# A change to a kernel

A Trainium2 kernel in raw Bass. Each change is traced through the code before it is run; then its result is given, and at the end why.

## The inputs

From the reference program:

~~~python
kernel_name = 'mk_flamingo_gated_d2_seqx_r8_9c915e'
~~~

The reference program's inputs, by name, type and shape:

~~~text
x: float32 [16, 64, 512]
ctx_4096: float32 [16, 64, 512]
mask_BxSxS2_ff1: float32 [16, 64, 64]
g_xattn: float32 [2]
g_ffn: float32 [2]
L0_xattn_Wq: float32 [64, 64]
L0_xattn_bq: float32 [64]
L0_xattn_Wk: float32 [64, 64]
L0_xattn_bk: float32 [64]
L0_xattn_Wv: float32 [64, 64]
L0_xattn_bv: float32 [64]
L0_xattn_Wo: float32 [64, 64]
L0_xattn_bo: float32 [64]
L0_ffn_gate: float32 [8, 16]
L0_ffn_kernel: float32 [512, 512]
L0_ffn_bias: float32 [512]
L0_ffn_lora_A: float32 [16, 32, 512]
L0_ffn_lora_B: float32 [16, 512, 32]
L0_ffn_lora_A_shared: float32 [32, 512]
L0_ffn_lora_B_shared: float32 [512, 32]
L1_xattn_wq: float32 [512, 4096]
L1_xattn_wk: float32 [512, 1024]
L1_xattn_wv: float32 [512, 1024]
L1_xattn_wo: float32 [4096, 512]
L1_ffn_router_w: float32 [4, 512]
L1_ffn_A: float32 [4, 16, 512]
L1_ffn_B: float32 [4, 512, 16]
~~~

## The kernel

This version passes the check below. Parts that the changes do not touch are left out, as marked.

~~~python
from contextlib import ExitStack
import numpy as np
import concourse.bass as bass
from concourse import mybir
F32 = mybir.dt.float32
F32R = mybir.dt.float32r
ALU = mybir.AluOpType
ACT = mybir.ActivationFunctionType
AX_X = mybir.AxisListType.X
P = 128
BATCH, SEQ, D = 16, 64, 512
PAIRS = BATCH * SEQ // P
# ... lines 13 to 24 stand in the diff
HALF = P // RANK
GROUPS, GH, DK = 8, 4, 128
MASKED = -1e9
HUGE = 3e38
EXPERTS, ERANK = 4, 16
MID = EXPERTS * ERANK
LORA_SCALE = 4.0
ds = bass.ds
def after(eng, sem, value):
    if not isinstance(value, int) or value > 0:
        eng.wait_ge(sem, value)
def three_passes(pe, out, weights, moving, k_steps, part=None):
    last = None
    for k in part or range(k_steps):
        wh, wl = weights(k)
        mh, ml = moving(k)
        for n, (w, m) in enumerate(((wl, mh), (wh, ml), (wh, mh))):
            last = pe.matmul(out, w, m, start=(k == 0 and n == 0), stop=(k == k_steps - 1 and n == 2))
    return last
class Pool:
    def __init__(self, nc, ctx, stage):
        self.nc, self.ctx, self.stage = nc, ctx, stage
    def sb(self, name, shape, dt=F32):
        return self.ctx.enter_context(self.nc.sbuf_tensor(f"{self.stage}_{name}", shape, dt))
    def ps(self, name, shape):
        return self.ctx.enter_context(self.nc.psum_tensor(f"{self.stage}_{name}", shape, F32))
    def sem(self, name):
        return self.ctx.enter_context(self.nc.semaphore(f"{self.stage}_{name}"))
class RowNorm:
# ... lines 54 to 59 left out
    def moments_of(self, dve, src, turn):
# ... lines 61 to 68 left out
        dve.tensor_scalar(self.moments[:, 1:2], self.moments[:, 1:2], EPS, None, ALU.add).then_inc(self.steps, 1)
# ... lines 70 to 72 left out
    def root(self, pool, turn):
        pool.wait_ge(self.steps, self.STEPS * turn + 5)
        pool.tensor_tensor(self.rstd[:], self.moments[:, 1:2], self.power[:], ALU.pow).then_inc(self.rooted, 1)
    def apply(self, dve, out, src, turn):
        dve.wait_ge(self.rooted, turn + 2)
        dve.tensor_scalar(out, src, self.moments[:, 0:1], self.rstd[:], ALU.subtract, ALU.mult)\
           .then_inc(self.applied, 1)
def tile_of(x, t):
    return x[:, ds(t, 1), :].rearrange("p o d -> p (o d)")
def layer_0_attention(nc, a, x_all, ident, gates, k_dram, v_dram, ffn):
    with ExitStack() as ctx:
        al = Pool(nc, ctx, "a")
        ctx_t = al.sb("ctx_t", [P, 2, D])
        big = ffn.lora[:].rearrange("p (k h) n -> p k (h n)", k=KT)
        ctxTh = al.sb("ctxTh", [P, KT, PAIRS * P], F32R)
        ctxTl = al.sb("ctxTl", [P, KT, PAIRS * P], F32R)
        wvh = al.sb("wvh", [P, KT, GROUPS * DK], F32R)
# ... lines 90 to 134 stand in the diff
                eng.tensor_tensor(ctxTl[:, k], big[:, k], ctxTh[:, k].bitcast(F32), ALU.subtract).then_inc(done, 1)
        wk_view = a["wk"].rearrange("(k p) n -> p k n", p=P)
        x_view = a["x"].rearrange("(t p) d -> p t d", p=P)
        ctx_view = a["ctx"].rearrange("(t p) d -> p t d", p=P)
        block = ctx.enter_context(nc.Block())
        @block.sync
        def _(sp):
            def load_wk(g):
                after(sp, s["wlo"], g)
                sp.dma_start(land[:], wk_view[:, :, ds(g * DK, DK)]).then_inc(s["wk_in"], 16)
            def load_ctx(p):
                if not isinstance(p, int) or p >= 2:
                    sp.wait_ge(s["l0v"], p - 1)
# ... lines 148 to 150 left out
            def store(g):
# ... lines 152 to 154 left out
                sp.wait_ge(s["v1_ev"], g + 1)
                sp.dma_start(v_dram[:, :, ds(g, 1), :].rearrange("g p o n -> p g (o n)"),
                             vrow[:].rearrange("p h n -> p (h n)").rearrange("p (g n) -> p g n", n=DK))\
                  .then_inc(s["v_st"], 16)
            sp.dma_start(x_all[:, 0], x_view[:, 0]).then_inc(s["x0_in"], 16)
# ... lines 160 to 163 left out
            sp.dma_start(x_all[:, 1], x_view[:, 1]).then_inc(s["x1_in"], 16)
            for k in range(KT):
                sp.wait_ge(s["ctx_lo_a" if k < KT // 2 else "ctx_lo_b"], k % (KT // 2) + 1)
                sp.dma_start(big[:, k], a["wv"][k * P:k * P + P, :]).then_inc(wv_in[k], 16)
            sp.dma_start(x_all[:, 2:], x_view[:, 2:]).then_inc(s["x_in"], 16)
# ... lines 169 to 171 left out
            sp.wait_ge(s["wv_lo"], KT)
# ... lines 173 to 179 left out
            sp.wait_ge(s["k_st"], 16 * GROUPS)
            sp.wait_ge(s["v_st"], 16 * GROUPS)
        @block.scalar
        def _(act):
            act.wait_ge(s["zeroed"], 1)
# ... lines 185 to 191 stand in the diff
            def split_wk(g):
                act.wait_ge(s["wk_in"], 16 * g + 16)
                after(act, s["k1"], g)
                act.activation(wh[:], land[:], ACT.Copy).then_inc(s["whi"], 1)
            def take_tile(p):
                after(act, s["v1"], p)
# ... lines 198 to 256 stand in the diff
            act.wait_ge(s["ctx_lo_a"], KT // 2)
            act.wait_ge(s["ctx_lo_b"], KT // 2)
            take_tile(0)
            act.wait_ge(s["tab_in"], TABLES)
            act.activation(gates[:], gates[:], ACT.Tanh).then_inc(s["gate"], 1)
# ... lines 262 to 268 stand in the diff
            body(0, before=False)
# ... lines 270 to 280 stand in the diff
            pool.memset(kpad[:], 0.0).then_inc(s["zeroed"], 1)
# ... lines 282 to 287 stand in the diff
                pool.tensor_tensor(wl[:], land[:], wh[:].bitcast(F32), ALU.subtract).then_inc(s["wlo"], 1)
            def rotate_k(p, h):
                if isinstance(p, int) and p == 0 and h == 0:
                    pool.wait_ge(s["tab_in"], TABLES)
                pool.wait_ge(s["ksw"], 4 * p + 2 * h + 2)
                kv = ksw[:, h].rearrange("p (b q) -> p b q", q=SEQ)
                pool.tensor_tensor(kv, kv, sink[:].rearrange("p (o q) -> p o q", o=1)
                                   .broadcast_to([P, D // SEQ, SEQ]), ALU.mult).then_inc(s["kt2"], 1)
                pool.wait_ge(s["kt2"], 2 * p + h + 1)
                pool.wait_ge(s["kcos"], 2 * p + h + 1)
                pool.tensor_tensor(krot[:, h], krot[:, h], ksw[:, h], ALU.add).then_inc(s["kready"], 1)
            def x_update(p):
# ... lines 300 to 325 stand in the diff
            body(0, before=False)
            with pool.Fori(1, PAIRS - 1) as p:
                body(p)
            body(PAIRS - 1, more=False)
            x_update(PAIRS - 1)
        @block.vector
        def _(dve):
            def k_cos(p, h):
# ... lines 334 to 503 stand in the diff
        self.lora = al.sb("lora", [P, 2 * LORA_CHUNKS, D])
        self.lora_a, self.lora_b = self.lora[:, 0:LORA_CHUNKS], self.lora[:, LORA_CHUNKS:]
        self.a_all = al.sb("a_all", [P, KT, PAIRS, 2 * RANK])
        self.gcol = al.sb("gcol", [P, LORA_CHUNKS, PAIRS])
# ... lines 508 to 511 left out
    def mix_gates(self, dve):
        dve.wait_ge(self.loaded, 16 * self.LOADS)
        for c in range(LORA_CHUNKS):
            dve.tensor_tensor(self.mix[:, c], self.gcol[:, c].rearrange("p (b o) -> p b o", o=1)
                              .broadcast_to([P, PAIRS, RANK]),
                              self.eye_r[:].rearrange("p (o r) -> p o r", o=1).broadcast_to([P, PAIRS, RANK]),
                              ALU.mult).then_inc(self.mixed, 1)
    def effective_a(self, pe, bank, k):
        if k == 0:
            pe.wait_ge(self.mixed, LORA_CHUNKS)
        after(pe, self.a_ev, max(k - 1, 0))
        for c in range(LORA_CHUNKS):
            last = pe.matmul(bank, self.lora_a[:, c, k * P:k * P + P], self.mix[:, c].rearrange("p b r -> p (b r)"),
                             start=(c == 0), stop=(c == LORA_CHUNKS - 1))
        last.then_inc(self.a, 1)
# ... lines 527 to 537 left out
def layer_0_ffn(nc, a, x_all, ident, gates, xTh, xTl, ffn, att):
    with ExitStack() as ctx:
        al = Pool(nc, ctx, "f")
# ... lines 541 to 544 left out
        xn, xn2 = al.sb("xn", [P, D]), al.sb("xn2", [P, D])
# ... lines 546 to 653 left out
        def _(pe):
            def effective_b(h):
                for c in range(LORA_CHUNKS):
                    last = pe.matmul(out_ps[:, h], mix[:, c, h * HALF:h * HALF + HALF].rearrange("p b r -> p (b r)"),
                                     lora_b[:, c], start=(c == 0), stop=(c == LORA_CHUNKS - 1))
                last.then_inc(s["eff"], 1)
            def transpose(p):
                pe.wait_ge(norm1.applied, p + 1)
                after(pe, s["t1_ev"], p)
                for k in range(KT):
                    last = pe.transpose(t1_ps[:, k], xn[:, k * P:k * P + P], ident[:])
                last.then_inc(s["t1"], 1)
# ... lines 666 to 728 left out
        self.xn = al.sb("xn", [P, 2, D])
        self.xnT = al.sb("xnT", [P, 2, KT, P])
        self.mid = al.sb("mid", [P, PAIRS, MID + EXPERTS])
        self.norm = RowNorm(al, "norm")
# ... lines 733 to 736 left out
        for half in (slice(0, MID), slice(MID, 2 * MID)):
# ... lines 738 to 748 left out
    def apply(self, dve, x_all, t):
        after(dve, self.t, t - 1)
        self.norm.apply(dve, self.xn[:, t % 2], x_all[:, t], t)
    def transpose(self, pe, ident, t_ps, t):
        if 0 <= t < PAIRS:
            pe.wait_ge(self.norm.applied, t + 1)
            after(pe, self.t_ev, t)
            for k in range(KT):
                last = pe.transpose(t_ps[:, k], self.xn[:, t % 2, k * P:k * P + P], ident[:])
            last.then_inc(self.t, 1)
# ... lines 759 to 782 left out
        self.kT = al.sb("kT", [P, PAIRS * P])
        self.vr = al.sb("vr", [P, PAIRS, DK])
        self.s = {n: al.sem(n) for n in ("tab_in", "mask_in", "wq_in", "wo_in", "k_in", "v_in", "wq_hi", "wq_lo", "q")}
# ... lines 786 to 810 left out
        h, half = i % GH, i // GH
# ... lines 812 to 818 left out
    def wq_low(self, pool, g, part=None):
# ... lines 820 to 823 left out
def layer_1_attention(nc, a, x_all, gates, ident, xTh, xTl, att, experts):
    with ExitStack() as ctx:
        al = Pool(nc, ctx, "g")
        cosq, sinq, cap, wqh, wql = att.cosq, att.sinq, att.cap, att.wqh, att.wql
        wo_land, kT, vr = att.wo_land, att.kT, att.vr
        woh, wol = al.sb("woh", [P, GH, D], F32R), al.sb("wol", [P, GH, D], F32R)
        qT = al.sb("qT", [P, BATCH, GH, SEQ])
        qcos, qsw = al.sb("qcos", [P, 2, D]), al.sb("qsw", [P, 2, D])
        S = al.sb("S", [P, PAIRS, 2, P])
        smax, ssum, srec = (al.sb(n, [P, PAIRS, 4]) for n in ("smax", "ssum", "srec"))
        PT = al.sb("PT", [P, PAIRS, 2 * P])
        oh, ol = al.sb("oh", [P, 2, GH, 2, SEQ], F32R), al.sb("ol", [P, 2, GH, 2, SEQ], F32R)
        a_ps = att.a_ps
        s_ps = [al.ps("s_ps0", [P, D]), al.ps("s_ps1", [P, D])]
        o_ps = [al.ps(f"o_ps{b}", [P, GH, SEQ]) for b in range(2)]
# ... lines 839 to 852 left out
        def bank(kind, i, first=False):
# ... lines 854 to 889 left out
            def exp(g, c):
                act.wait_ge(s["sub"], CH * g + c + 1)
                t = S[:, 2 * c:2 * c + 2]
                act.activation(t, t, ACT.Exp).then_inc(s["expd"], 1)
# ... lines 894 to 991 left out
        def _(dve):
# ... lines 993 to 1006 left out
            def rotate(g, i):
# ... lines 1008 to 1012 left out
                h, half = i % GH, i // GH
                dve.tensor_tensor(qT[:, half * 8:half * 8 + 8, h, :], qcos[:, i % 2].rearrange(per_seq, q=SEQ),
                                  qsw[:, i % 2].rearrange(per_seq, q=SEQ), ALU.add).then_inc(s["qrot"], 1)
            def rows(t, c):
                return t[:, 2 * c:2 * c + 2].rearrange("p t n -> p (t n)").rearrange("p (n o) -> p n o", o=1)\
                    .broadcast_to([P, 8, SEQ])
            def chunk(c):
                return S[:, 2 * c:2 * c + 2].rearrange("p t h n -> p (t h n)").rearrange("p (n k) -> p n k", k=SEQ)
            def stat(t, c):
                return t[:, 2 * c:2 * c + 2].rearrange("p t n -> p (t n)")
            def group(g, q=True):
                def limit(c):
                    dve.wait_ge(s["score"], CH * g + c + 1)
                    for t in range(2):
                        last = dve.tensor_tensor(
# ... lines 1028 to 1031 left out
                def less_max(c):
                    dve.wait_ge(s["cap"], CH * g + c + 1)
                    dve.tensor_reduce(stat(smax, c), chunk(c), AX_X, ALU.max).then_inc(s["mx"], 1)
                    dve.wait_ge(s["mx"], CH * g + c + 1)
                    dve.tensor_tensor(chunk(c), chunk(c), rows(smax, c), ALU.subtract).then_inc(s["sub"], 1)
                def normalise(c):
                    dve.wait_ge(s["expd"], CH * g + c + 1)
                    dve.tensor_reduce(stat(ssum, c), chunk(c), AX_X, ALU.add).then_inc(s["ssum"], 1)
                    dve.wait_ge(s["ssum"], CH * g + c + 1)
                    dve.reciprocal(stat(srec, c), stat(ssum, c)).then_inc(s["srec"], 1)
                    dve.wait_ge(s["srec"], CH * g + c + 1)
                    dve.tensor_tensor(chunk(c), chunk(c), rows(srec, c), ALU.mult).then_inc(s["norm"], 1)
# ... lines 1044 to 1048 left out
                def add(g, t):
# ... lines 1050 to 1114 left out
        def _(pe):
# ... lines 1116 to 1129 left out
            def project_q(g, i, first=False):
                if i == 0:
                    pe.wait_ge(s["wq_lo"], KT * g + KT)
                if not first:
                    wait_bank(g - 1, "q", i)
                elif i >= 2:
                    pe.wait_ge(s["qcos"], i - 1)
                att.q_tile(pe, bank("q", i, first)[:], i, xTh, xTl)
            def group(g, q=True):
                pe.wait_ge(s["k_in"], 16 * g + 16)
                for c in range(CH):
                    if c % 2 == 0:
                        pe.wait_ge(s["qrot"], QT * g + GH * (1 + c // 2))
                    if c < 2:
                        after(pe, s["pt"], PAIRS * g)
                    else:
                        pe.wait_ge(s["cap"], CH * g + c - 1)
                    for t in range(2):
                        for h in range(2):
# ... lines 1149 to 1157 stand in the diff
                    after(pe, s["olo"], 2 * (PAIRS * g + t))
                    for b in range(2):
                        r = slice(b * SEQ, b * SEQ + SEQ)
                        last = pe.matmul(o_ps[b][:].rearrange("p h q -> p (h q)"), vr[r, t, :], PT[r, t, :],
                                         start=True, stop=True)
                    last.then_inc(s["av"], 1)
                parts = (wqh, wql) if not q else (woh, wol)
                def project_out(g, t, kind="out", parts=(woh, wol)):
# ... lines 1166 to 1172 left out
                def transpose(t):
                    pe.wait_ge(s["norm"], CH * g + t // 2 + 1)
                    if t >= 2:
                        pe.wait_ge(s["pt"], PAIRS * g + t - 1)
                    for h in range(2):
                        last = pe.transpose(s_ps[t % 2][:, h * P:h * P + P], S[:, t, h], ident[:])
                    last.then_inc(s["t"], 1)
# ... lines 1180 to 1213 left out
def layer_1_ffn(nc, a, x_all, ident, gates, experts, out):
    with ExitStack() as ctx:
        al = Pool(nc, ctx, "h")
# ... lines 1217 to 1249 left out
        def _(dve):
# ... lines 1251 to 1281 left out
            def low(t):
                dve.wait_ge(s["m_hi"], t + 1)
                rows = parts[MID:, t % 2]
# ... lines 1285 to 1298 left out
        def _(pe):
# ... lines 1300 to 1305 left out
            for t in range(PAIRS):
                pe.wait_ge(s["weighed"], t + 1)
                after(pe, s["m_lo"], t - 1)
                pe.transpose(t_ps[t % 2][:], weighed[:, t].rearrange("p c m -> p (c m)"), ident[:]).then_inc(s["mt"], 1)
# ... lines 1310 to 1312 left out
def flamingo_gated(nc, a, out):
    k_dram = nc.dram_tensor("k_scratch", (GROUPS, P, PAIRS * P), F32, kind="Internal").ap()
    v_dram = nc.dram_tensor("v_scratch", (GROUPS, P, PAIRS, DK), F32, kind="Internal").ap()
    with ExitStack() as ctx:
        al = Pool(nc, ctx, "all")
        x_all = al.sb("x_all", [P, PAIRS, D])
        ident = al.sb("ident", [P, P])
        gates = al.sb("gates", [P, 4])
        ffn = FfnInputs(Pool(nc, ctx, "ffn"))
        layer_0_attention(nc, a, x_all, ident, gates, k_dram, v_dram, ffn)
        al = Pool(nc, ctx, "att")
        xTh = al.sb("xTh", [P, KT, PAIRS * P], F32R)
        xTl = al.sb("xTl", [P, KT, PAIRS * P], F32R)
        att = AttentionInputs(al, k_dram, v_dram)
        layer_0_ffn(nc, a, x_all, ident, gates, xTh, xTl, ffn, att)
        experts = Experts(Pool(nc, ctx, "exp"))
        layer_1_attention(nc, a, x_all, gates, ident, xTh, xTl, att, experts)
        layer_1_ffn(nc, a, x_all, ident, gates, experts, out)
def rotary_tables(scale):
    freq = 1.0 / np.float32(10000.0) ** (np.arange(0, DK, 2, dtype=np.float32) / np.float32(DK))
    angle = (np.arange(SEQ, dtype=np.float32)[:, None] * freq[None, :]).T.astype(np.float64)
    cos, sin = np.cos(angle) * scale, np.sin(angle) * scale
# ... lines 1335 to 1344 stand in the diff
    lower = np.arange(EXPERTS)[None, :] < np.arange(EXPERTS)[:, None]
    c["first"] = np.tile(lower.astype(np.float32).reshape(1, -1), (P, 1))
    return c
def kernel(**inputs):
    import concourse.bacc as bacc
    from concourse.bass_utils import run_bass_kernel_spmd
    i = {k: np.asarray(v) for k, v in inputs.items()}
    rows = BATCH * SEQ
    arrays = {
        "x": i["x"].reshape(rows, D),
        "ctx": i["ctx_4096"].reshape(rows, D),
# ... lines 1356 to 1380 left out
~~~

## The check

Each version is built for the chip and then run in the instruction-level simulator with its race detector on. The run must end, and the outputs must be finite and agree with the reference within bounds. A version can fail by a data race, a semaphore race, a deadlock, NaN or inf, wrong values, a read of memory that it has not written, or a refusal by the build. The simulator fills memory that was never written with NaN and refuses most reads of bytes that still belong to an earlier tile.

## Change 1, to the kernel above

~~~diff
--- before.py
+++ after.py
@@ -13,12 +13,15 @@
 KT = D // P
 EPS = 1e-5
 WIN, PAD, HD0 = 16, 8, 8
-ROWS0 = P // HD0
-PADDED = PAD + D + WIN - PAD - 1
-STRIP = 2 * ROWS0
+STRIP = 32
 STRIPS = P // STRIP
-BURSTS = WIN // STRIPS
-TAP_ORDER = [8 * half + 2 * strip + odd for half in range(2) for odd in range(2) for strip in range(STRIPS)]
+QUAD = STRIP // HD0
+STRETCH = 32
+STRETCHES = D // STRETCH
+PER_HALF = STRETCHES // 2
+SPAN = STRETCH + WIN - 1
+PITCH = 64
+PADDED = D - STRETCH + PITCH
 LORAS, RANK = 16, 32
 LORA_CHUNKS = LORAS * RANK // P
 INNER = 2 * RANK + 1
@@ -90,45 +93,44 @@
         wvl = al.sb("wvl", [P, KT, GROUPS * DK], F32R)
         w_diag = al.sb("w_diag", [P, 4, P])
         bias = al.sb("bias", [P, 4])
-        pick = al.sb("pick", [P, 2, STRIP])
+        head, qbias = al.sb("head", [P, QUAD]), al.sb("qbias", [P, QUAD])
+        band = al.sb("band", [P, SPAN])
         cosk, sink = al.sb("cosk", [P, SEQ]), al.sb("sink", [P, SEQ])
         gbo = al.sb("gbo", [P, 1])
         xn = al.sb("xn", [P, D])
         norm = RowNorm(al, "norm")
+        qx = al.sb("qx", [P, STRETCHES, QUAD, STRETCH])
         kpad, vpad = al.sb("kpad", [P, PADDED]), al.sb("vpad", [P, PADDED])
-        prod = al.sb("prod", [P, 2 * STRIPS, D])
-        sT = al.sb("sT", [P, 2, D])
-        probs = al.sb("probs", [P, 4, WIN, ROWS0])
-        smax, ssum, srec = (al.sb(n, [P, 4, ROWS0]) for n in ("smax", "ssum", "srec"))
-        rep = al.sb("rep", [P, 4, 4, P])
-        ev = al.sb("ev", [P, 4, D])
-        evs = al.sb("evs", [P, 4, D])
-        evq = al.sb("evq", [P, 2, D])
+        S = al.sb("S", [P, 2, STRIPS, PER_HALF, PITCH])
+        smax, ssum, srec = (al.sb(n, [P, STRIPS * PER_HALF]) for n in ("smax", "ssum", "srec"))
+        PT = al.sb("PT", [P, PER_HALF // 2, STRIPS, P])
+        vT = al.sb("vT", [P, 2, PER_HALF // 2, P])
+        att = al.sb("att", [P, 2, 2, PER_HALF // 2, STRETCH])
         otmp = al.sb("otmp", [P, D])
         land = al.sb("land", [P, KT, DK])
         wh, wl = al.sb("wh", [P, KT, DK], F32R), al.sb("wl", [P, KT, DK], F32R)
         tokh, tokl = al.sb("tokh", [P, KT, P], F32R), al.sb("tokl", [P, KT, P], F32R)
         ksw, krot = al.sb("ksw", [P, 2, D]), al.sb("krot", [P, 2, D])
         vrow = al.sb("vrow", [P, 2, D])
-        q_ps, k_ps = al.ps("q_ps", [P, D]), al.ps("k_ps", [P, D])
-        s_ps = al.ps("s_ps", [P, 2, D])
-        e_ps = [al.ps("e_ps0", [P, D]), al.ps("e_ps1", [P, D])]
-        e_ps = [s_ps[:, 0], s_ps[:, 1], e_ps[0][:], e_ps[1][:]]
+        s_ps = al.ps("s_ps", [P, STRIPS, D])
+        o_ps = al.ps("o_ps", [P, 2, D])
         kv_ps = [al.ps("kv_ps0", [P, D]), al.ps("kv_ps1", [P, D])]
         eff_ps = [bank[:, 0:PAIRS * RANK] for bank in kv_ps]
-        po = k_ps
+        q_ps, k_ps, v_ps = o_ps[:, 1], o_ps[:, 0], o_ps[:, 0]
         s = {n: al.sem(n) for n in (
             "x0_in", "x1_in", "x_in", "ctx_in", "small_in", "wk_in", "zeroed", "tab_in", "gate", "ctx_hi", "ctx_lo_a", "ctx_lo_b",
-            "wv_hi", "wv_lo",
-            "l0q", "l0k", "l0v", "k_ev", "v_ev", "prod", "score", "sT_ev", "sc", "mx", "sub", "expd",
-            "ssum", "srec", "norm", "rep", "e", "ev", "pair", "quad", "pick_in", "osum", "o_ev", "x_add",
+            "wv_hi", "wv_lo", "mask_in", "qbias",
+            "l0q", "l0k", "l0v", "q_ev", "k_ev", "v_ev", "score", "limited", "mx", "sub", "expd",
+            "ssum", "srec", "norm", "pt", "pt_ev", "vt", "vt_ev", "pv", "part", "att", "osum", "o_ev", "x_add",
             "whi", "wlo", "tok", "k0", "k1", "v0", "v1", "ksw", "kcos", "kt2", "kready", "v0_ev", "v1_ev",
             "k_st", "v_st")}
         ctxT_in = [al.sem(f"ctxT_in{k}") for k in range(KT)]
         wv_in = [al.sem(f"wv_in{k}") for k in range(KT)]
         SMALL = 16 * 4
         TABLES = 16 * 4
-        QUADS = WIN // 4
+        BANKS = PER_HALF // 2
+        def first_of(b):
+            return b // 2 * 4 + b % 2
         def ctx_low(eng, chunks, done):
             for k in chunks:
                 eng.wait_ge(s["ctx_hi"], k + 1)
@@ -185,7 +187,8 @@
             for h in (0, 64):
                 act.dma_start(w_diag[h:h + 64, :, h:h + 64], a["W4"].rearrange("c (n o) -> c n o", n=4)).then_inc(s["small_in"], 16)
                 act.dma_start(bias[h:h + 64, :], a["b4"]).then_inc(s["small_in"], 16)
-            act.dma_start(pick[:].rearrange("p o c -> p (o c)"), a["pick"]).then_inc(s["pick_in"], 16)
+            act.dma_start(head[:], a["head"]).then_inc(s["mask_in"], 16)
+            act.dma_start(band[:], a["band"]).then_inc(s["mask_in"], 16)
             for tensor, view in ((ident[:], a["ident"]), (cosk[:], a["cosk"]), (sink[:], a["sink"]),
                                  (gates[:], a["g4"].partition_broadcast(P))):
                 act.dma_start(tensor, view).then_inc(s["tab_in"], 16)
@@ -198,59 +201,78 @@
                 cols = ds(p * P, P)
                 act.activation(tokh[:], ctxTh[:, :, cols].bitcast(F32), ACT.Copy)
                 act.activation(tokl[:], ctxTl[:, :, cols].bitcast(F32), ACT.Copy).then_inc(s["tok"], 1)
+            def q_evacuate(p):
+                act.wait_ge(s["l0q"], p + 1)
+                for h in range(QUAD):
+                    last = act.activation(qx[:, :, h], q_ps.rearrange("p (i t) -> p i t", t=STRETCH), ACT.Identity,
+                                          bias=qbias[:, h:h + 1], scale=head[:, h:h + 1])
+                last.then_inc(s["q_ev"], 1)
             def k_evacuate(p):
                 act.wait_ge(s["l0k"], p + 1)
-                after(act, s["prod"], WIN * p)
-                act.activation(kpad[:, PAD:PAD + D], k_ps[:], ACT.Identity, bias=bias[:, 1:2]).then_inc(s["k_ev"], 1)
-            def out_evacuate(p):
-                act.wait_ge(s["osum"], QUADS * p + QUADS)
+                act.activation(kpad[:, PAD:PAD + D], k_ps, ACT.Identity, bias=bias[:, 1:2]).then_inc(s["k_ev"], 1)
+            def v_evacuate(p):
+                act.wait_ge(s["l0v"], p + 1)
+                after(act, s["vt"], 2 * p)
+                act.activation(vpad[:, PAD:PAD + D], v_ps, ACT.Identity, bias=bias[:, 2:3]).then_inc(s["v_ev"], 1)
+            def out_evacuate(p, bank):
+                act.wait_ge(s["osum"], p + 1)
                 after(act, s["x_add"], p)
-                act.activation(otmp[:], po[:], ACT.Identity, bias=gbo[:], scale=gates[:, 0:1]).then_inc(s["o_ev"], 1)
+                act.activation(otmp[:], bank, ACT.Identity, bias=gbo[:], scale=gates[:, 0:1]).then_inc(s["o_ev"], 1)
+            def exp(p, h):
+                act.wait_ge(s["sub"], 2 * p + h + 1)
+                taps = S[:, h, :, :, 0:SPAN].rearrange("p g i k -> p (g i) k")
+                act.activation(taps, taps, ACT.Exp, scale=float(HD0) ** -0.5).then_inc(s["expd"], 1)
+            def keep_turned(p, h):
+                for b in range(BANKS):
+                    act.wait_ge(s["pt"], BANKS * (2 * p + h) + b + 1)
+                    act.activation(PT[:, b].rearrange("p g n -> p (g n)"), s_ps[:, b], ACT.Copy).then_inc(s["pt_ev"], 1)
+            def keep_values(p, h):
+                act.wait_ge(s["vt"], 2 * p + h + 1)
+                act.activation(vT[:, h].rearrange("p i n -> p (i n)"), o_ps[:, 1], ACT.Copy).then_inc(s["vt_ev"], 1)
             def swap_k(p, h):
                 act.wait_ge(s["kcos"], 2 * p + h + 1)
                 after(act, s["kready"], 2 * p)
-                act.activation(ksw[0:64, h], kv_ps[1 - h][64:128, :], ACT.Copy).then_inc(s["ksw"], 1)
-                act.activation(ksw[64:128, h], kv_ps[1 - h][0:64, :], ACT.Copy).then_inc(s["ksw"], 1)
-            def v_evacuate(p):
-                act.wait_ge(s["l0v"], p + 1)
-                after(act, s["ev"], WIN * p)
-                act.activation(vpad[:, PAD:PAD + D], kv_ps[0][:], ACT.Identity, bias=bias[:, 2:3]).then_inc(s["v_ev"], 1)
+                act.activation(ksw[0:64, h], kv_ps[h][64:128, :], ACT.Copy).then_inc(s["ksw"], 1)
+                act.activation(ksw[64:128, h], kv_ps[h][0:64, :], ACT.Copy).then_inc(s["ksw"], 1)
+            def row_evacuate(p, h):
+                act.wait_ge(s[f"v{h}"], p + 1)
+                if h == 0:
+                    after(act, s["v_st"], 16 * p)
+                act.activation(vrow[:, h], kv_ps[h][:], ACT.Copy).then_inc(s[f"v{h}_ev"], 1)
             def body(p, more=True, before=True):
                 if before:
-                    split_wk(p)
-                    v_evacuate(p)
-                for h in range(2):
-                    act.wait_ge(s["score"], BURSTS * p + 2 * h + 2)
-                    after(act, s["sc"], p)
-                    act.activation(sT[:, h], s_ps[:, h], ACT.Copy).then_inc(s["sT_ev"], 1)
-                    if h == 0:
-                        swap_k(p, 0)
+                    row_evacuate(p - 1, 1)
+                    take_tile(p)
+                v_evacuate(p)
                 if before:
-                    out_evacuate(p - 1)
-                act.wait_ge(s["sub"], p + 1)
-                act.activation(probs[:], probs[:], ACT.Exp, scale=float(HD0) ** -0.5).then_inc(s["expd"], 1)
+                    keep_turned(p - 1, 1)
+                exp(p, 0)
+                keep_values(p, 0)
+                swap_k(p, 0)
                 swap_k(p, 1)
-                act.wait_ge(s["v0"], p + 1)
-                after(act, s["v_st"], 16 * p)
-                act.activation(vrow[:, 0], kv_ps[1][:], ACT.Copy).then_inc(s["v0_ev"], 1)
-                act.wait_ge(s["norm"], p + 1)
-                for w in range(WIN):
-                    after(act, s["e"], WIN * p + max(w - 3, 0))
-                    act.activation(rep[:, w % 4].rearrange("p t (h c) -> p t h c", c=HD0),
-                                   probs[:, :, w, :].rearrange("p t (h o) -> p t h o", o=1)
-                                   .broadcast_to([P, 4, ROWS0, HD0]), ACT.Copy).then_inc(s["rep"], 1)
-                    if w == 2 and more:
-                        k_evacuate(p + 1)
-                    if w == 11:
-                        act.wait_ge(s["v1"], p + 1)
-                        act.activation(vrow[:, 1], kv_ps[0][:], ACT.Copy).then_inc(s["v1_ev"], 1)
-                    if w == 13 and more:
-                        take_tile(p + 1)
+                if more:
+                    split_wk(p + 1)
+                if before:
+                    out_evacuate(p - 1, o_ps[:, 0])
+                if more:
+                    q_evacuate(p + 1)
+                exp(p, 1)
+                keep_turned(p, 0)
+                if more:
+                    k_evacuate(p + 1)
+                keep_values(p, 1)
+                row_evacuate(p, 0)
             act.wait_ge(s["small_in"], SMALL)
+            act.wait_ge(s["mask_in"], 32)
+            for h in range(QUAD):
+                last = act.activation(qbias[:, h:h + 1], head[:, h:h + 1], ACT.Copy, scale=bias[:, 0:1])
+            last.then_inc(s["qbias"], 1)
+            act.wait_ge(s["qbias"], 1)
             for k in range(KT):
                 act.wait_ge(ctxT_in[k], 16)
                 act.activation(ctxTh[:, k], big[:, k], ACT.Copy).then_inc(s["ctx_hi"], 1)
                 if k == 1:
+                    q_evacuate(0)
                     act.wait_ge(s["zeroed"], 3)
                     k_evacuate(0)
             split_wk(0)
@@ -262,7 +284,6 @@
             act.wait_ge(s["gate"], 1)
             act.activation(gbo[:], bias[:, 3:4], ACT.Copy, scale=gates[:, 0:1]).then_inc(s["gate"], 1)
             act.wait_ge(s["gate"], 2)
-            v_evacuate(0)
             for k in range(KT):
                 act.wait_ge(wv_in[k], 16)
                 act.activation(wvh[:, k], big[:, k], ACT.Copy).then_inc(s["wv_hi"], 1)
@@ -270,11 +291,13 @@
             with act.Fori(1, PAIRS - 1) as p:
                 body(p)
             body(PAIRS - 1, more=False)
+            row_evacuate(PAIRS - 1, 1)
             ffn.keep_a(act, eff_ps[0], 0)
+            keep_turned(PAIRS - 1, 1)
             ffn.keep_a(act, eff_ps[1], 1)
-            out_evacuate(PAIRS - 1)
             ffn.keep_a(act, eff_ps[0], 2)
             ffn.keep_a(act, eff_ps[1], 3)
+            out_evacuate(PAIRS - 1, s_ps[:, 0])
         @block.gpsimd
         def _(pool):
             pool.memset(w_diag[:], 0.0).then_inc(s["zeroed"], 1)
@@ -282,6 +305,7 @@
             pool.memset(vpad[:], 0.0).then_inc(s["zeroed"], 1)
             norm.start(pool)
             norm.root(pool, 0)
+            pool.memset(S[:], 0.0).then_inc(s["zeroed"], 1)
             def split_wk(g):
                 pool.wait_ge(s["whi"], g + 1)
                 after(pool, s["k1"], g)
@@ -300,26 +324,17 @@
                 pool.wait_ge(s["o_ev"], p + 1)
                 xp = tile_of(x_all, p)
                 pool.tensor_tensor(xp, xp, otmp[:], ALU.add).then_inc(s["x_add"], 1)
-            def sum_two(p, j):
-                pool.wait_ge(s["ev"], WIN * p + 2 * j + 2)
-                after(pool, s["quad"], QUADS * p + max(j // 2 - 1, 0))
-                pool.tensor_tensor(evs[:, j % 4], ev[:, 2 * j % 4], ev[:, (2 * j + 1) % 4], ALU.add)\
-                    .then_inc(s["pair"], 1)
             def body(p, more=True, before=True):
-                if before:
-                    split_wk(p)
-                    sum_two(p - 1, WIN // 2 - 1)
-                    if more:
-                        norm.root(pool, p + 1)
+                if more:
+                    norm.root(pool, p + 1)
                 rotate_k(p, 0)
+                rotate_k(p, 1)
+                if more:
+                    split_wk(p + 1)
                 if before:
                     x_update(p - 1)
-                rotate_k(p, 1)
-                for j in range(WIN // 2 - 1 if more else WIN // 2):
-                    sum_two(p, j)
             ctx_low(pool, range(KT // 2, KT), s["ctx_lo_b"])
             split_wk(0)
-            norm.root(pool, 1)
             for k in range(KT):
                 pool.wait_ge(s["wv_hi"], k + 1)
                 pool.tensor_tensor(wvl[:, k], big[:, k], wvh[:, k].bitcast(F32), ALU.subtract).then_inc(s["wv_lo"], 1)
@@ -334,170 +349,200 @@
                 dve.wait_ge(s[f"k{h}"], p + 1)
                 after(dve, s["k_st"], 16 * p)
                 dve.tensor_tensor(krot[:, h].rearrange("p (b q) -> p b q", q=SEQ),
-                                  kv_ps[1 - h][:].rearrange("p (b q) -> p b q", q=SEQ),
+                                  kv_ps[h][:].rearrange("p (b q) -> p b q", q=SEQ),
                                   cosk[:].rearrange("p (o q) -> p o q", o=1).broadcast_to([P, D // SEQ, SEQ]),
                                   ALU.mult).then_inc(s["kcos"], 1)
-            def weigh_v(p, w):
-                dve.wait_ge(s["e"], WIN * p + w + 1)
-                if w % 2 == 0:
-                    after(dve, s["pair"], 8 * p + max(w // 2 - 1, 0))
-                dve.tensor_tensor(ev[:, w % 4], e_ps[w % 4], vpad[:, w:w + D], ALU.mult).then_inc(s["ev"], 1)
-            def sum_four(p, m):
-                dve.wait_ge(s["pair"], 8 * p + 2 * m + 2)
-                after(dve, s["osum"], QUADS * p + max(m - 1, 0))
-                dve.tensor_tensor(evq[:, m % 2], evs[:, 2 * m % 4], evs[:, (2 * m + 1) % 4], ALU.add)\
-                   .then_inc(s["quad"], 1)
+            def rows(stat):
+                return stat[:].rearrange("p (n o) -> p n o", o=1).broadcast_to([P, STRIPS * PER_HALF, SPAN])
+            def taps_of(h):
+                return S[:, h, :, :, 0:SPAN].rearrange("p g i k -> p (g i) k")
+            def less_max(p, h):
+                n = 2 * p + h
+                taps = taps_of(h)
+                dve.wait_ge(s["score"], n + 1)
+                dve.tensor_tensor(taps, s_ps[:].rearrange("p g (i k) -> p (g i) k", k=PITCH)[:, :, 0:SPAN],
+                                  band[:].rearrange("p (o k) -> p o k", o=1).broadcast_to([P, STRIPS * PER_HALF, SPAN]),
+                                  ALU.min).then_inc(s["limited"], 1)
+                dve.wait_ge(s["limited"], n + 1)
+                dve.tensor_reduce(smax[:], taps, AX_X, ALU.max).then_inc(s["mx"], 1)
+                dve.wait_ge(s["mx"], n + 1)
+                dve.tensor_tensor(taps, taps, rows(smax), ALU.subtract).then_inc(s["sub"], 1)
+            def normalise(p, h):
+                n = 2 * p + h
+                taps = taps_of(h)
+                dve.wait_ge(s["expd"], n + 1)
+                dve.tensor_reduce(ssum[:], taps, AX_X, ALU.add).then_inc(s["ssum"], 1)
+                dve.wait_ge(s["ssum"], n + 1)
+                dve.reciprocal(srec[:], ssum[:]).then_inc(s["srec"], 1)
+                dve.wait_ge(s["srec"], n + 1)
+                dve.tensor_tensor(taps, taps, rows(srec), ALU.mult).then_inc(s["norm"], 1)
+            def gather(p, h):
+                n = 2 * p + h
+                dve.wait_ge(s["pv"], n + 1)
+                out = att[:, h].rearrange("p e i t -> p (e i) t")
+                heads = o_ps[:].rearrange("p e (i h t) -> p (e i) h t", h=QUAD, t=STRETCH)
+                dve.tensor_scalar(out, heads[:, :, 0], head[:, 0:1], None, ALU.mult).then_inc(s["part"], 1)
+                for q in range(1, QUAD):
+                    dve.wait_ge(s["part"], (QUAD - 1) * n + q)
+                    dve.scalar_tensor_tensor(out, heads[:, :, q], head[:, q:q + 1], out, ALU.mult, ALU.add)\
+                       .then_inc(s["part" if q < QUAD - 1 else "att"], 1)
             def body(p, more=True, before=True):
-                dve.wait_ge(s["l0q"], p + 1)
-                dve.wait_ge(s["k_ev"], p + 1)
-                for n, w in enumerate(TAP_ORDER):
-                    if n % STRIPS == 0:
-                        after(dve, s["score"], BURSTS * p + n // STRIPS - 1)
-                    dve.scalar_tensor_tensor(prod[:, n % (2 * STRIPS)], q_ps[:], bias[:, 0:1], kpad[:, w:w + D],
-                                             ALU.add, ALU.mult).then_inc(s["prod"], 1)
-                    if n in (1, 3) and before:
-                        weigh_v(p - 1, WIN - 2 + n // 2)
-                    if n == 6 and before:
-                        sum_four(p - 1, QUADS - 1)
-                    if n == 4 and not more:
-                        ffn.mix_gates(dve)
-                    if n == 8 and more:
-                        norm.moments_of(dve, tile_of(x_all, p + 1), p + 1)
-                    if n == 12 and more:
-                        norm.apply(dve, xn[:], tile_of(x_all, p + 1), p + 1)
-                    if n == 10:
-                        if not before:
-                            dve.wait_ge(s["tab_in"], TABLES)
-                        k_cos(p, 0)
-                scores = s_ps[:].rearrange("p h n -> p (h n)").rearrange("p (t w r) -> p t w r", t=4, w=WIN)
-                dve.wait_ge(s["sc"], p + 1)
-                dve.tensor_reduce(smax[:], scores.rearrange("p t w r -> p t r w"), AX_X, ALU.max).then_inc(s["mx"], 1)
-                dve.wait_ge(s["mx"], p + 1)
-                after(dve, s["rep"], WIN * p)
-                def by_row(stat):
-                    return stat[:].rearrange("p t (o r) -> p t o r", o=1).broadcast_to([P, 4, WIN, ROWS0])
-                dve.tensor_tensor(probs[:], scores, by_row(smax), ALU.subtract).then_inc(s["sub"], 1)
+                if before:
+                    gather(p - 1, 0)
+                less_max(p, 0)
+                if not before:
+                    dve.wait_ge(s["tab_in"], TABLES)
+                if more:
+                    norm.moments_of(dve, tile_of(x_all, p + 1), p + 1)
+                k_cos(p, 0)
+                if more:
+                    dve.wait_ge(s["l0q"], p + 1)
+                    norm.apply(dve, xn[:], tile_of(x_all, p + 1), p + 1)
+                normalise(p, 0)
                 k_cos(p, 1)
-                dve.wait_ge(s["expd"], p + 1)
-                dve.tensor_reduce(ssum[:], probs[:].rearrange("p t w r -> p t r w"), AX_X, ALU.add).then_inc(s["ssum"], 1)
-                dve.wait_ge(s["ssum"], p + 1)
-                dve.reciprocal(srec[:], ssum[:]).then_inc(s["srec"], 1)
-                dve.wait_ge(s["srec"], p + 1)
-                dve.tensor_tensor(probs[:], probs[:], by_row(srec), ALU.mult).then_inc(s["norm"], 1)
-                dve.wait_ge(s["v_ev"], p + 1)
-                for w in range(WIN - 2 if more else WIN):
-                    weigh_v(p, w)
-                    if w in (6, 10, 13):
-                        sum_four(p, (w - 5) // 4)
+                if before:
+                    gather(p - 1, 1)
+                less_max(p, 1)
+                if not more:
+                    ffn.mix_gates(dve)
+                normalise(p, 1)
             dve.wait_ge(s["x0_in"], 16)
             norm.moments_of(dve, x_all[:, 0], 0)
             norm.apply(dve, xn[:], x_all[:, 0], 0)
             ctx_low(dve, range(KT // 2), s["ctx_lo_a"])
-            dve.wait_ge(s["small_in"], SMALL)
+            dve.wait_ge(s["mask_in"], 32)
+            dve.wait_ge(s["zeroed"], 4)
             dve.wait_ge(s["x1_in"], 16)
             body(0, before=False)
             dve.wait_ge(s["x_in"], 16)
             with dve.Fori(1, PAIRS - 1) as p:
                 body(p)
             body(PAIRS - 1, more=False)
-            sum_four(PAIRS - 1, QUADS - 1)
+            gather(PAIRS - 1, 0)
+            gather(PAIRS - 1, 1)
         @block.tensor
         def _(pe):
-            def k_proj(h):
-                return three_passes(pe, kv_ps[1 - h][:], lambda k: (wh[:, k], wl[:, k]),
-                                    lambda k: (ctxTh[:, k, h * D:h * D + D], ctxTl[:, k, h * D:h * D + D]), KT)
-            def v_proj(h, part=None):
-                return three_passes(pe, kv_ps[1 - h][:], lambda k: (tokh[:, k], tokl[:, k]),
-                                    lambda k: (wvh[:, k, h * D:h * D + D], wvl[:, k, h * D:h * D + D]), KT, part)
-            def q_and_k(p):
+            def k_proj(p, h):
+                if h == 0:
+                    pe.wait_ge(s["wlo"], p + 1)
+                    after(pe, s["v0_ev"], p)
+                else:
+                    after(pe, s["v1_ev"], p)
+                three_passes(pe, kv_ps[h][:], lambda k: (wh[:, k], wl[:, k]),
+                             lambda k: (ctxTh[:, k, h * D:h * D + D], ctxTl[:, k, h * D:h * D + D]), KT).then_inc(s[f"k{h}"], 1)
+            def v_proj(p, h):
+                if h == 0:
+                    pe.wait_ge(s["tok"], p + 1)
+                pe.wait_ge(s["kcos"], 2 * p + h + 1)
+                pe.wait_ge(s["ksw"], 4 * p + 2 * h + 2)
+                three_passes(pe, kv_ps[h][:], lambda k: (tokh[:, k], tokl[:, k]),
+                             lambda k: (wvh[:, k, h * D:h * D + D], wvl[:, k, h * D:h * D + D]), KT).then_inc(s[f"v{h}"], 1)
+            def project_q(p):
                 pe.wait_ge(norm.applied, p + 1)
-                pe.matmul(q_ps[:], w_diag[:, 0], xn[:], start=True, stop=True).then_inc(s["l0q"], 1)
+                pe.matmul(q_ps, w_diag[:, 0], xn[:], start=True, stop=True).then_inc(s["l0q"], 1)
+            def project_k(p):
                 pe.wait_ge(s["ctx_in"], 16 * p + 16)
-                if not isinstance(p, int) or p >= 2:
-                    pe.wait_ge(s["o_ev"], p - 1)
-                pe.matmul(k_ps[:], w_diag[:, 1], tile_of(ctx_t, p % 2), start=True, stop=True).then_inc(s["l0k"], 1)
-            def out_sum(p, j):
-                pe.wait_ge(s["quad"], QUADS * p + j + 1)
-                pe.matmul(po[:], w_diag[:, 3], evq[:, j % 2], start=(j == 0), stop=(j == QUADS - 1))\
-                    .then_inc(s["osum"], 1)
+                pe.matmul(k_ps, w_diag[:, 1], tile_of(ctx_t, p % 2), start=True, stop=True).then_inc(s["l0k"], 1)
+            def project_v(p):
+                pe.matmul(v_ps, w_diag[:, 2], tile_of(ctx_t, p % 2), start=True, stop=True).then_inc(s["l0v"], 1)
+            def project_out(p, bank):
+                pe.wait_ge(s["att"], 2 * p + 2)
+                for h in range(2):
+                    last = pe.matmul(bank[:, h * (D // 2):(h + 1) * (D // 2)], w_diag[:, 3],
+                                     att[:, h].rearrange("p e (n c) t -> p n e (c t)", c=2), start=True, stop=True)
+                last.then_inc(s["osum"], 1)
+            def score(p, h):
+                for slot in range(PER_HALF):
+                    n = h * PER_HALF + first_of(slot // 2) + slot % 2 * 2
+                    for g in range(STRIPS):
+                        r = slice(g * STRIP, g * STRIP + STRIP)
+                        last = pe.matmul(s_ps[:, g, slot * PITCH:slot * PITCH + SPAN], qx[r, n].rearrange("p h t -> p (h t)"),
+                                         kpad[r, n * STRETCH:n * STRETCH + SPAN], start=True, stop=True)
+                last.then_inc(s["score"], 1)
+            def turn(p, h):
+                pe.wait_ge(s["norm"], 2 * p + h + 1)
+                for b in range(BANKS):
+                    for g in range(STRIPS):
+                        last = pe.transpose(s_ps[:, b, g * P:g * P + P],
+                                            S[:, h, g, 2 * b:2 * b + 2].rearrange("p i k -> p (i k)"), ident[:])
+                    last.then_inc(s["pt"], 1)
+            def turn_values(p, h):
+                for b in range(BANKS):
+                    n = (h * PER_HALF + first_of(b)) * STRETCH
+                    last = pe.transpose(o_ps[:, 1, b * P:b * P + P], vpad[:, n:n + P], ident[:])
+                last.then_inc(s["vt"], 1)
+            def attend(p, h):
+                n = 2 * p + h
+                pe.wait_ge(s["vt_ev"], n + 1)
+                for b in range(BANKS):
+                    pe.wait_ge(s["pt_ev"], BANKS * n + b + 1)
+                    for g in range(STRIPS):
+                        c = slice(g * STRIP, g * STRIP + STRIP)
+                        for e in range(2):
+                            r = slice(e * PITCH, e * PITCH + SPAN)
+                            last = pe.matmul(o_ps[c, e, b * P:b * P + P], vT[r, h, b, c], PT[r, b, g], start=True, stop=True)
+                last.then_inc(s["pv"], 1)
             def body(p, more=True, before=True):
-                after(pe, s["v1_ev"], p)
-                pe.matmul(kv_ps[0][:], w_diag[:, 2], tile_of(ctx_t, p % 2), start=True, stop=True).then_inc(s["l0v"], 1)
+                pe.wait_ge(s["q_ev"], p + 1)
+                pe.wait_ge(s["k_ev"], p + 1)
+                after(pe, s["pt_ev"], BANKS * (2 * p - 1))
+                score(p, 0)
+                after(pe, s["att"], 2 * p - 1)
+                project_v(p)
+                if not before:
+                    pe.wait_ge(s["ctx_lo_a"], KT // 2)
+                    pe.wait_ge(s["ctx_lo_b"], KT // 2)
+                k_proj(p, 0)
+                pe.wait_ge(s["limited"], 2 * p + 1)
                 if before:
-                    pe.wait_ge(s["ev"], WIN * p - 2)
+                    turn(p - 1, 1)
+                else:
+                    pe.wait_ge(s["tab_in"], TABLES)
+                pe.wait_ge(s["v_ev"], p + 1)
+                turn_values(p, 0)
+                k_proj(p, 1)
                 if before:
-                    out_sum(p - 1, 2)
-                for burst in range(BURSTS):
-                    half, odd = divmod(burst, 2)
-                    pe.wait_ge(s["prod"], WIN * p + STRIPS * (burst + 1))
-                    for strip in range(STRIPS):
-                        last = pe.matmul(s_ps[strip * STRIP:strip * STRIP + STRIP, half], pick[:, odd],
-                                         prod[:, STRIPS * (burst % 2) + strip], start=(odd == 0), stop=(odd == 1))
-                    last.then_inc(s["score"], 1)
-                    if burst == (0 if before else 1):
-                        pe.wait_ge(s["wlo"], p + 1)
-                        after(pe, s["v0_ev"], p)
-                        if not before:
-                            pe.wait_ge(s["ctx_lo_a"], KT // 2)
-                            pe.wait_ge(s["ctx_lo_b"], KT // 2)
-                        k_proj(0).then_inc(s["k0"], 1)
-                    if burst == 1 and before:
-                        out_sum(p - 1, QUADS - 1)
-                    if burst == 2:
-                        pe.wait_ge(s["v_ev"], p + 1)
-                        k_proj(1).then_inc(s["k1"], 1)
+                    attend(p - 1, 1)
+                after(pe, s["pt_ev"], BANKS * (2 * p))
+                score(p, 1)
+                if before:
+                    pe.wait_ge(s["att"], 2 * p)
+                    project_out(p - 1, o_ps[:, 0])
+                pe.wait_ge(s["vt_ev"], 2 * p + 1)
+                if more:
+                    project_q(p + 1)
                 if not before:
-                    pe.wait_ge(s["tab_in"], TABLES)
-                pe.wait_ge(s["sT_ev"], 2 * p + 2)
-                for t in range(4):
-                    for h in range(2):
-                        c = (2 * (t % 2) + h) * P
-                        last = pe.transpose(s_ps[:, t // 2, c:c + P], sT[:, h, t * P:t * P + P], ident[:])
-                last.then_inc(s["sc"], 1)
-                pe.wait_ge(s["ksw"], 4 * p + 2)
-                pe.wait_ge(s["kcos"], 2 * p + 1)
-                pe.wait_ge(s["tok"], p + 1)
-                if isinstance(p, int) and p == 0:
                     pe.wait_ge(s["wv_lo"], KT)
-                v_proj(0).then_inc(s["v0"], 1)
+                v_proj(p, 0)
+                pe.wait_ge(s["limited"], 2 * p + 2)
+                turn(p, 0)
+                if before:
+                    pe.wait_ge(s["o_ev"], p)
                 if more:
-                    q_and_k(p + 1)
-                pe.wait_ge(s["ksw"], 4 * p + 4)
-                pe.wait_ge(s["kcos"], 2 * p + 2)
-                v_proj(1, [0])
-                for w in range(WIN):
-                    pe.wait_ge(s["rep"], WIN * p + w + 1)
-                    after(pe, s["ev"], WIN * p + max(w - 3, 0))
-                    for t in range(4):
-                        last = pe.transpose(e_ps[w % 4][:, t * P:t * P + P], rep[:, w % 4, t], ident[:])
-                    last.then_inc(s["e"], 1)
-                    if w in (2, 5, 8):
-                        k = (w + 1) // 3
-                        last = v_proj(1, [k])
-                        if k == KT - 1:
-                            last.then_inc(s["v1"], 1)
-                    if w == 10:
-                        if more:
-                            pe.wait_ge(s["k_ev"], p + 2)
-                        elif before:
-                            pe.wait_ge(s["o_ev"], p)
-                        out_sum(p, 0)
-                    if w == 13:
-                        out_sum(p, 1)
+                    project_k(p + 1)
+                    pe.wait_ge(s["q_ev"], p + 2)
+                turn_values(p, 1)
+                v_proj(p, 1)
+                if more:
+                    pe.wait_ge(s["k_ev"], p + 2)
+                attend(p, 0)
             pe.wait_ge(s["small_in"], SMALL)
-            q_and_k(0)
-            pe.wait_ge(s["pick_in"], 16)
+            project_q(0)
+            project_k(0)
             body(0, before=False)
             with pe.Fori(1, PAIRS - 1) as p:
                 body(p)
             body(PAIRS - 1, more=False)
+            pe.wait_ge(s["v0_ev"], PAIRS)
+            ffn.effective_a(pe, eff_ps[0], 0)
+            turn(PAIRS - 1, 1)
             pe.wait_ge(s["v1_ev"], PAIRS)
-            ffn.effective_a(pe, eff_ps[0], 0)
-            out_sum(PAIRS - 1, 2)
             ffn.effective_a(pe, eff_ps[1], 1)
-            out_sum(PAIRS - 1, QUADS - 1)
+            pe.wait_ge(s["att"], 2 * PAIRS - 1)
+            attend(PAIRS - 1, 1)
             ffn.effective_a(pe, eff_ps[0], 2)
             ffn.effective_a(pe, eff_ps[1], 3)
+            project_out(PAIRS - 1, s_ps[:, 0])
 class FfnInputs:
     LOADS = 5
     def __init__(self, al):
@@ -1149,9 +1194,10 @@
                             for b in range(2):
                                 n = 4 * c + 2 * t + b
                                 col = ((2 * t + h) * 2 + b) * SEQ
-                                last = pe.matmul(s_ps[c % 2][:, col:col + SEQ],
-                                                 qT[:, n, 2 * h:2 * h + 2, :].rearrange("p h q -> p (h q)"),
-                                                 kT[:, n * SEQ:n * SEQ + SEQ], start=True, stop=True)
+                                for side in range(2):
+                                    last = pe.matmul(s_ps[c % 2][side * SEQ:side * SEQ + SEQ, col:col + SEQ],
+                                                     qT[:, n, 2 * h + side, :], kT[:, n * SEQ:n * SEQ + SEQ],
+                                                     start=True, stop=True)
                     last.then_inc(s["score"], 1)
                 def attend(t):
                     pe.wait_ge(s["pt"], PAIRS * g + t + 1)
@@ -1335,10 +1381,9 @@
     return (np.concatenate([cos, cos]).astype(np.float32), np.concatenate([-sin, sin]).astype(np.float32))
 def constants():
     c = {"ident": np.eye(P, dtype=np.float32)}
-    pick = np.zeros((P, 2, STRIP), np.float32)
-    for odd in range(2):
-        pick[np.arange(P), odd, odd * ROWS0 + np.arange(P) // HD0] = 1.0
-    c["pick"] = pick.reshape(P, 2 * STRIP)
+    c["head"] = (np.arange(P)[:, None] % STRIP // HD0 == np.arange(QUAD)[None, :]).astype(np.float32)
+    tap = np.arange(SPAN)[None, :] - np.arange(P)[:, None] % STRETCH
+    c["band"] = np.where((tap >= 0) & (tap < WIN), HUGE, -HUGE).astype(np.float32)
     c["cosk"], c["sink"] = rotary_tables(1.0)
     c["cosq"], c["sinq"] = rotary_tables(float(DK) ** -0.5)
     c["eye_r"] = (np.arange(P)[:, None] % RANK == np.arange(RANK)[None, :]).astype(np.float32)
~~~

### Trace

1. The diff in order.
- Constants: `STRIP=32`, `STRIPS=4`, `QUAD=4`, `STRETCH=32`, `STRETCHES=16`, `PER_HALF=8`, `SPAN=47`, `PITCH=64`, `PADDED=544`.
- Buffers: `pick`, `prod`, `sT`, `probs`, `rep`, `ev`, `evs`, `evq` go. `head`, `qbias`, `band`, `qx`, `S`, `PT`, `vT`, `att` come.
- PSUM: `s_ps` 4 banks, `o_ps` 2, `kv_ps` 2. `k_ps` and `v_ps` are `o_ps[:, 0]`; `q_ps` is `o_ps[:, 1]`. Semaphores `pt_ev`, `vt`, `vt_ev`, `pv`, `part`, `att`, `limited`, `q_ev` and others are new.
- ACT: loads of `head` and `band`, the evacuations, `keep_turned`, `keep_values`, a new body order.
- Pool: memset of `S`, a new body order, no `sum_two`.
- DVE: `less_max`, `normalise`, `gather`.
- PE: `score`, `turn`, `turn_values`, `attend`, `project_out`.
- Layer 1: each score matmul is split into two 64-column halves.
- Host: `head` and `band` replace `pick`.

2. Space. PSUM is 4 + 2 + 2 = 8 banks, which fits. SBUF removed: 256 + 16384 + 4096 + 4096 + 768 + 8192·3 + 4096 + 4216 = 58488 bytes. Added: 32 + 188 + 8192 + 4352 + 16384 + 384 + 8192 + 4096 + 2048 = 43868. The stage shrinks.

3. Does any window leave `kpad` or `vpad`? The last stretch reads 480..526 of 544. `first_of` gives 0, 1, 4, 5, so the last value window starts at 13·32 = 416 and ends at 544, exactly the size. The margins are zeroed by `pool.memset`, and ACT waits `s["zeroed"], 3` before its first pad write. `S` columns 47..63 are read by `turn`; `dve.wait_ge(s["zeroed"], 4)` precedes every `norm` increment. Closed.

4. Is the arithmetic the same? Row `(h t)` of a score meets key column k, and `band` keeps 0 <= k - t < 16, the old taps w. The `min` with -3e38 followed by subtraction of the maximum stays finite, and exp gives 0. `head` selects `p % 32 // 8 == h`, the 8-channel heads. Slots 2b and 2b+1 hold stretches `first_of(b)` and `first_of(b)+2`; `vpad[:, n:n + P]` puts them at rows 0 and 64, matching `e * PITCH`. In `project_out`, b = 2n+c gives stretch 4n+2e+c, which is the order of `p n e (c t)`. Values agree.

5. Row tiles. `score` uses row group g and writes only bank g of `s_ps`. `attend` uses row start 64e and writes only bank e of `o_ps`. The Trainium skill's PSUM page forbids different row tiles in one bank at once; within each loop that does not happen. The layer 1 split keeps one row tile and two column tiles over disjoint partitions of a bank, which the same page allows. No accumulation group is broken by its `start=True`.

6. `part` counts: `gather` n raises `part` three times and `att` once. The waits are 3n+1, 3n+2 and 3n+3, so each meets its own predecessor.

7. `s_ps` reuse. `score(p, 0)` waits `pt_ev` 4(2p-1), which is the end of `keep_turned(p-1, 0)`. `turn(p-1, 1)` follows `limited` 2p+1. `score(p, 1)` waits 8p, the end of `keep_turned(p-1, 1)`. `turn(p, 0)` waits `limited` 2p+2. All four hand-overs are covered.

8. `o_ps[:, 0]` reuse. `project_v(p)` waits `att` 2p-1, so `gather(p-1, 0)` has read. `attend(p-1, 1)` comes after the PE's wait on `v_ev` p+1. `project_out(p-1)` waits `att` 2p. `project_k(p+1)` waits `o_ev` p. `attend(p, 0)` waits `k_ev` p+2. This bank is guarded.

9. `o_ps[:, 1]` reuse, first trip p = 0. PE issues `turn_values(0, 1)`, which writes all 512 columns of `o_ps[:, 1]` and raises `vt` to 2. The reader is `keep_values(0, 1)`: `act.wait_ge(s["vt"], 2 * p + h + 1)`, then the copy of `o_ps[:, 1]`, raising `vt_ev` to 2. After it PE runs `v_proj(0, 1)`, `pe.wait_ge(s["k_ev"], p + 2)`, then `attend(0, 0)`, whose e = 1 matmuls write `o_ps[c, 1, b * P:b * P + P]`. Must these matmuls wait for the copy?
 - `attend` waits `vt_ev` n+1 = 1, met by `keep_values(0, 0)`, an earlier copy.
 - It waits `pt_ev` 1..4, raised by `keep_turned(0, 0)`.
 - `k_ev` 2 is raised by `k_evacuate(1)`.
 - `v_proj(0, 1)` waits `kcos` 2 and `ksw` 4, raised before those.

 ACT's order is `keep_turned(p, 0)`, `k_evacuate(p + 1)`, `keep_values(p, 1)`. Every wait is met before the copy that needs the bank. `vt_ev` 2 would cover it, and nothing asks for it here. When `k_ev` reaches 2, PE may start overwriting the bank just as ACT starts reading it.

10. Middle trip, p = 3. `turn_values(3, 0)` raises `vt` to 7; `keep_values(3, 0)` would raise `vt_ev` to 7. PE then does `k_proj(3, 1)` (wait `v1_ev` 3, raised at the head of ACT's body) and `attend(2, 1)` with n = 5: waits `vt_ev` 6 and `pt_ev` 21..24. ACT's order is `keep_turned(2, 1)`, `exp(3, 0)`, `keep_values(3, 0)`, so both are met before the copy. The wait `pe.wait_ge(s["vt_ev"], 2 * p + 1)` stands only before `project_q`, after `attend`. The same hole appears here. At p = 7 both forms recur, the first even without the `k_ev` wait. The closing `attend(PAIRS - 1, 1)` has n = 15 and waits 16, the last copy, so that one is safe.

11. Could another edge order them? Queue order on PE says nothing about ACT; the overview page of the Trainium skill says engines synchronise only through semaphores. The PSUM page adds that a TensorE write and a ScalarE access in one bank and quadrant at once raise a collision. No DVE or Pool increment awaited by PE in that window follows `keep_values`: `gather(0, 0)` itself waits on `attend`.

12. Deadlock. In body p, ACT's `split_wk(p + 1)` needs `k1` p+1, and `k_proj(p, 1)` has no need of later ACT work. `project_q(p + 1)` needs `norm.applied`, which DVE gives before `normalise(p, 0)`. `q_evacuate(p + 1)` follows it and precedes `exp(p, 1)`, whose DVE input does not need it. No cycle shows. The SP loop (lines 173 to 179) is left out; whether `load_wk(g + 1)` precedes `store(g)` there cannot be read. Even a stall there in body 0 would not order step 9's pair.

13. `qx`, `kpad`, `PT`, `vT` and `att` are each rewritten only after a PE increment that follows their last matmul read. `project_out` feeds a four-dimensional moving pattern to a flat output of equal count, 256; the Trainium skill does not name a shape rule against it.

14. Weighing. The unordered pair in step 9 exists on every schedule in the first body: `keep_values(0, 1)` reads `o_ps[:, 1]` while `attend(0, 0)` writes it. Wrong values could follow, but the race detector should report the pair first. The SP order and a build refusal are only possible. The forecast is a data race on PSUM.

Verdict before the run: it fails with a data race (chance of passing: 4 in 100).

### Result

The version failed with a data race.

~~~text
PsumBankConflict: PSUM bank conflict (core 0): PE WRITE(a_o_ps) and the earlier Activation READ(a_o_ps) both use PSUM bank 5, partitions 0-31, and nothing orders them: the earlier instruction is Activation instruction #51 and engine PE is only synchronized with Activation instructions through #50.
Prior Instruction I-225 : ACT Activation wait:S[a_vt]>=2 out=[dt.float32@a_vT_set+512:[[1024, 128], [1, 512]]] in=[dt.float32@a_o_ps_set+512:[[1024, 128], [1, 512]], 0, 1, 0] func=ActivationFunctionType.Copy  update:S[a_vt_ev]++1
Current Instruction I-923 :  PE Matmult out=[dt.float32@a_o_ps_set+512:[[1024, 32], [1, 128]]] in=[dt.float32@a_PT_set+131072:[[2048, 47], [1, 128]], dt.float32@a_vT_set+65536:[[1024, 47], [1, 32]]] start_tensor_calc=True stop_tensor_calc=True tile_size=(64, 32) tile_position=(64, 0) 
~~~

## Trying a fix

Step 9 found this fault: Activation #51 is `keep_values(0, 1)`, with `a_vt` >= 2, reading `a_o_ps` bank 5; the PE write I-923 is the e = 1 matmul of `attend(0, 0)`, ordered only through #50. Step 10's `attend(p - 1, 1)` has the same gap and is mended too.

~~~diff
--- before.py
+++ after.py
@@ -503,4 +503,5 @@
                 k_proj(p, 1)
                 if before:
+                    pe.wait_ge(s["vt_ev"], 2 * p + 1)
                     attend(p - 1, 1)
                 after(pe, s["pt_ev"], BANKS * (2 * p))
@@ -526,4 +527,5 @@
                 if more:
                     pe.wait_ge(s["k_ev"], p + 2)
+                pe.wait_ge(s["vt_ev"], 2 * p + 2)
                 attend(p, 0)
             pe.wait_ge(s["small_in"], SMALL)
~~~

Each in-loop `attend` now waits for the newest copy out of `o_ps[:, 1]`: counts 2p+1 and 2p+2. PE issues the matching `turn_values` earlier, and ACT reaches both copies without needing that `attend`, so no cycle arises. The closing `attend` keeps its count of 16, the last one raised. Counts and space are otherwise unchanged. The remaining risk is a second fault hidden in the new hand-overs, the left-out SP loop or the values. Chance of passing: 80 in 100.

The patched version passed the check.

The run confirms that the two waits let the program end with values in bounds; the patched version was not run on a chip. It cures the fault by ordering the writes after the copy. It orders slightly more than the fault needs: the e = 0 matmuls, which write the other bank of `o_ps`, now wait for the copy too. No run tested either hunk alone, so the need for the one at `attend(p - 1, 1)` rests on the code.

## Why change 1 failed

The wait that makes an operand ready does not free the bank that the result goes to unless it also covers the earlier accesses to that bank; a write must also be ordered after the earlier reads of the bytes that it replaces, and against every other engine's access to the same bank and quadrant. Before the change, `e_ps` had a wait that did this: `after(pe, s["ev"], WIN * p + max(w - 3, 0))`. By the Trainium skill's PSUM page, a TensorE write and a ScalarE access in one bank and quadrant at once raise an error and spoil the read; an early write also replaces values not yet copied, so results on a chip can be wrong.

The trace in hindsight. The forecast was right, and by the true cause; step 9 decided it. Step 10's second place, `attend(p - 1, 1)` against `keep_values(p, 0)`, was not run as a failure of its own; the patched version closes it with a wait for 2p + 1. Step 12 left the SP loop open, since its lines are left out. The patched version ends its run, so that loop does not stall it, and its pass also settles step 14's doubt about a build refusal.

To carry over. When a PSUM bank is written again, check that the write is ordered after the last read of its earlier contents on each engine that reads it, by a wait of its own or by an earlier one. A wait for the copy that produced the write's operand is enough only if it also covers those reads.
